# A change to a kernel

A Trainium2 kernel in raw Bass. Each change is traced through the code before it is run; then its result is given, and at the end why.

## The inputs

From the reference program:

~~~python
kernel_name = 'mk_perceiver_d2_seqx_r4_c3dc92'
~~~

The reference program's inputs, by name, type and shape:

~~~text
x: float32 [1, 128, 512]
ctx_2048: float32 [1, 12544, 512]
itok_BxS_0_1023: int32 [1, 128]
L0_xattn_W_kvc: float32 [512, 128]
L0_xattn_W_dq: float32 [512, 192]
L0_xattn_W_uq: float32 [192, 2048]
L0_xattn_W_qr: float32 [192, 1024]
L0_xattn_W_uk: float32 [128, 2048]
L0_xattn_W_kr: float32 [128, 64]
L0_xattn_W_uv: float32 [128, 2048]
L0_xattn_W_o: float32 [2048, 512]
L0_attn_proj_w: float32 [512, 512]
L0_attn_proj_b: float32 [512]
L0_attn_qkv_w: float32 [1536, 512]
L0_attn_qkv_b: float32 [1536]
L0_attn_attn_out_w: float32 [512, 512]
L0_attn_attn_out_b: float32 [512]
L0_attn_ln_g: float32 [512]
L0_attn_ln_b: float32 [512]
L0_attn_in_proj_w: float32 [2048, 512]
L0_attn_conv_w: float32 [1024, 4]
L0_attn_conv_b: float32 [1024]
L0_attn_x_proj_w: float32 [160, 1024]
L0_attn_dt_proj_w: float32 [1024, 128]
L0_attn_dt_proj_b: float32 [1024]
L0_attn_A_log: float32 [1024, 16]
L0_attn_D: float32 [1024]
L0_attn_out_proj_w: float32 [512, 1024]
L0_ffn_w1: float32 [1408, 512]
L0_ffn_w2: float32 [1408, 512]
L0_ffn_w3: float32 [512, 1408]
L1_xattn_wq: float32 [512, 512]
L1_xattn_bq: float32 [512]
L1_xattn_wkv: float32 [1024, 512]
L1_xattn_bkv: float32 [1024]
L1_xattn_wp: float32 [512, 512]
L1_xattn_bp: float32 [512]
L1_attn_wq_a: float32 [512, 384]
L1_attn_q_a_ln_w: float32 [384]
L1_attn_wq_b: float32 [384, 3072]
L1_attn_wkv_a: float32 [512, 192]
L1_attn_kv_a_ln_w: float32 [128]
L1_attn_wkv_b: float32 [128, 4096]
L1_attn_wo: float32 [2048, 512]
L1_ffn_router_w: float32 [32, 512]
L1_ffn_e_bias: float32 [32]
L1_ffn_W_gate: float32 [32, 512, 256]
L1_ffn_W_up: float32 [32, 512, 256]
L1_ffn_W_down: float32 [32, 256, 512]
L1_ffn_shared_gate: float32 [512, 512]
L1_ffn_shared_up: float32 [512, 512]
L1_ffn_shared_down: float32 [512, 512]
~~~

## The kernel

This version passes the check below. Parts that the changes do not touch are left out, as marked.

~~~python
from contextlib import ExitStack
import numpy as np
import concourse.bass as bass
from concourse import mybir
ALU = mybir.AluOpType
ACT = mybir.ActivationFunctionType
# ... lines 7 to 12 stand in the diff
KC = D // P
H = 16
LK = 12544
WIN = 9
TB = 8
NB = P // TB
WK = WIN * TB
# ... lines 20 to 24 left out
NE = 32
CAP = 5
# ... lines 27 to 36 stand in the diff
             kb=36736, s=42496, pT=32128, ocT=34176, ohT=38784)
L0A_W = dict(proj=21888, qkv=23936, ao=30080, inp=32128, xp=40320, dt=41600, out=42624, rows=46720)
L0A_T = dict(hT=16896, qkT=17408, v=18432, p=18944, pT=19968, cT=20992, ao=16896,
             u=17408, sz=18456, uc=19480, dl=20504, ud=21528, Bb=22552, Cb=24600, dA=26648,
# ... lines 41 to 53 stand in the diff
class Steps:
    def __init__(self, sem, names):
        names = " ".join(names[:LAST]).split()
        self.sem, self.names, self.n = sem, names, 0
# ... lines 58 to 79 left out
DVE_STEPS = [
    "idx xn0 xT0 qc0 qn0 qr0 qa0 g0 g2 g4 g6 g8 kc kr krT kb sub0 P0 PT0 oc oh0 x1",
# ... lines 82 to 88 stand in the diff
def build(nc, A, out):
    with ExitStack() as st:
        def sb(name, shape, dt=F32):
            return st.enter_context(nc.sbuf_tensor(name, shape, dt))
# ... lines 93 to 98 stand in the diff
        cst = sb("cst", [P, 721])
        ones = sb("ones", [P, P])
        cols = sb("cols", [P, 204])
# ... lines 102 to 108 left out
        pk = st.enter_context(nc.psum_tensor("pk", [P, 8, 512], F32))
        ident = cst[:, 0:128]
        ropeT = cst[:, 128:256]
        before = cst[:, 256:384]
# ... lines 113 to 116 left out
        def R(off, *shape, rows=P):
            n = 1
            for s in shape:
                n *= s
            v = big[0:rows, off:off + n]
            if len(shape) == 1:
                return v
            names = "abcd"[:len(shape)]
# ... lines 125 to 130 stand in the diff
        pool_s = Steps(sem("pool_steps"), POOL_STEPS)
        dve_chain = sem("dve_chain")
        act_chain = sem("act_chain")
        var_ready = sem("var_ready")
        rstd_ready = sem("rstd_ready")
        consts_set = sem("consts_set")
        gathered = sem("gathered")
# ... lines 138 to 155 stand in the diff
        loop_chain = sem("loop_chain")
        gu_done = sem("gate_up_done")
        eg_done = sem("expert_exp_done")
        h_done = sem("expert_h_done")
        hT_done = sem("expert_h_turned")
        hTc_done = sem("expert_hT_copied")
        dn_done = sem("expert_down_done")
        L = loads
        block = st.enter_context(nc.Block())
        @block.sync
        def _(sp):
            def load(dst, name, group):
                sp.dma_start(dst, A[name]).then_inc(L[group], 16)
# ... lines 169 to 186 left out
            if LAST >= 2:
# ... lines 188 to 196 left out
                load(R(w["w3"], 5632), "w3", "w3")
            if LAST >= 4:
                sp.wait_ge(*dve_s["x2"])
# ... lines 200 to 234 stand in the diff
                load(R(w["sg"], 2048), "sgw", "shared")
# ... lines 236 to 251 stand in the diff
        @block.gpsimd
        def _(pool):
# ... lines 254 to 270 left out
            if LAST >= 2:
# ... lines 272 to 275 left out
                for c in range(DC):
# ... lines 277 to 283 left out
                    nc.gpsimd.tensor_tensor(dm, dl[:, c, :].unsqueeze(1).broadcast_to([P, NS, P]),
                                            eA.unsqueeze(2).broadcast_to([P, NS, P]),
                                            ALU.mult).then_inc(*pool_s.done(f"dm{c}"))
            if LAST >= 3:
# ... lines 288 to 293 stand in the diff
            if LAST >= 6:
                inverse_root(7, 8)
        @block.tensor
        def _(pe):
            mm = nc.tensor.matmul
# ... lines 299 to 312 left out
            def project(bank, w, x, n, kcs, n0=0, start=True, stop=True):
                for c in range(kcs):
                    m = mm(pk[:, bank, 0:n], x[:, c, :], w[:, c, n0:n0 + n],
                           start=(start and c == 0), stop=(stop and c == kcs - 1),
                           skip_group_check=not (start and stop))
# ... lines 318 to 351 left out
            qn = R(t["qn"], H, P)
# ... lines 353 to 394 left out
            qa, qr, krT = R(t["qa"], NB, P), R(t["qr"], NB, P), R(t["krT"], WIN, P)
# ... lines 396 to 407 left out
            pT, kb = R(t["pT"], NB, P, rows=WK), R(t["kb"], NB, P, rows=WK)
# ... lines 409 to 422 left out
            if LAST >= 2:
# ... lines 424 to 429 left out
                hT = R(t["hT"], KC, P)
# ... lines 431 to 446 left out
                pT = R(t["pT"], 8, P)
# ... lines 448 to 504 left out
            if LAST >= 4:
                w, t = L1X_W, L1X_T
                pe.wait_ge(*dve_s["wq4"])
                wq, wp = R(w["wq"], KC, D), R(w["wp"], KC, D)
# ... lines 509 to 511 left out
                m.then_inc(*pe_s.done("wqT4"))
# ... lines 513 to 515 left out
                m.then_inc(*pe_s.done("wpT4"))
                pe.wait_ge(*dve_s["wqT4"])
                turn_x(4, 0)
# ... lines 519 to 549 stand in the diff
                def unit(u, i, first=False, last=False, prev=None):
                    n_ = i * 8 + u
# ... lines 552 to 616 stand in the diff
                unit(0, 0, first=True)
                with pe.Fori(0, STEPS - 1) as i:
# ... lines 619 to 623 left out
                turn_w, weigh, pt = values(8, STEPS - 1)
                pe.wait_ge(exp_done, 8 * STEPS)
# ... lines 626 to 631 left out
                pe.wait_ge(*dve_s["o4"])
                for c in range(KC):
                    m = turn(pk[:, 0, c * P:(c + 1) * P], xn[:, c * P:(c + 1) * P])
                m.then_inc(*pe_s.done("oT4"))
                pe.wait_ge(*dve_s["oT4"])
                project(1, R(w["wq"], KC, D), xT, D, KC).then_inc(*pe_s.done("y4"))
            if LAST >= 5:
# ... lines 639 to 646 stand in the diff
                ql = R(t["ql"], 3, P)
                for c in range(3):
                    m = turn(pk[:, 3, c * P:(c + 1) * P], ql[:, c, :])
# ... lines 650 to 652 left out
                turn(pk[:, 4, P:2 * P], R(t["kpe"], P)).then_inc(*pe_s.done("kT5"))
                pe.wait_ge(*dve_s["kT5"])
                qlT = R(t["qlT"], 3, P)
                project_T(0, R(w["qbn"], 3, 2048), qlT, H, 3).then_inc(*pe_s.done("qn5"))
                project_T(4, R(w["qbp"], 3, 2048), qlT, H, 3).then_inc(*pe_s.done("qp5"))
# ... lines 658 to 663 stand in the diff
                    m = mm(pk[:, 4 + b, :], ckT[:, 0, :], R(w["kbv"], 2048)[:, b * 512:(b + 1) * 512], start=True, stop=True)
                m.then_inc(*pe_s.done("v5"))
                pe.wait_ge(*dve_s["kn5"])
                pe.wait_ge(*act_s["kn5"])
                qn, qp, kn = R(t["qn"], H, P), R(t["qp"], H, P), R(t["kn"], H, P)
# ... lines 669 to 681 left out
                v, pT = R(t["v"], H, P), R(t["kn"], H, P)
# ... lines 683 to 689 left out
            if LAST >= 6:
# ... lines 691 to 693 left out
                pe.wait_ge(L["shared"], 96)
                project(1, R(w["router"], KC, NE), xT, NE, KC).then_inc(*pe_s.done("rt6"))
                project_T(3, R(w["sg"], KC, D), xT, 4, KC).then_inc(*pe_s.done("sg6"))
                project_T(4, R(w["su"], KC, D), xT, 4, KC).then_inc(*pe_s.done("su6"))
                pe.wait_ge(*dve_s["sg6"])
                project(7, R(w["sd"], KC, D), R(t["sgt"], KC, P), D, KC, stop=False).then_inc(*pe_s.done("sd6"))
# ... lines 700 to 706 stand in the diff
                    m.then_inc(gu_done, 1)
                def down(e, s, final=False):
                    hh = R(t["hh"] + (s % 2) * 256, 2, P)
                    hT = R(t["hT"] + (s % 2) * 256, 2, P)
                    pe.wait_ge(h_done, e + 1)
                    for c in range(2):
# ... lines 713 to 719 stand in the diff
                    m.then_inc(dn_done, 1)
                pe.wait_ge(L["ring0"], 16)
                gate_up(0, 0)
                n = NE // SLOTS
                with pe.Fori(0, n - 1) as i:
                    for s in range(SLOTS):
                        e = i * SLOTS + s
                        if s < SLOTS - 1:
                            pe.wait_ge(L[f"ring{s + 1}"], i * 16 + 16)
# ... lines 729 to 739 left out
        def _(act):
            def copy(dst, src):
                return nc.scalar.activation(dst, src, ACT.Copy)
# ... lines 743 to 768 left out
            if LAST >= 2:
# ... lines 770 to 785 left out
                for c in range(DC):
                    act.wait_ge(*pool_s[f"dm{c}"])
                    dA = R(t["dA"] + (c % 2) * 2048, 2048)
                    nc.scalar.activation(dA, dA, ACT.Exp, scale=-1.0).then_inc(*act_s.done(f"dA{c}"))
            if LAST >= 3:
# ... lines 791 to 793 left out
                nc.scalar.activation(e[:, 1024:FF], pk[:, 2, 0:384], ACT.Sigmoid, scale=-1.0).then_inc(*act_s.done("e3"))
            if LAST >= 4:
                t = L1X_T
                act.wait_ge(*pe_s["wqT4"])
# ... lines 798 to 810 stand in the diff
                    for hh in range(4):
# ... lines 812 to 837 stand in the diff
                two("kn5", t["kn"], 0).then_inc(*act_s.done("kn5"))
                two("v5", t["v"], 4).then_inc(*act_s.done("v5"))
                act.wait_ge(*dve_s["sub5"])
                p5 = R(t["p"], 2048)
                nc.scalar.activation(p5, p5, ACT.Exp, scale=float(192.0 ** -0.5)).then_inc(*act_s.done("P5"))
                two("PT5", t["kn"], 4).then_inc(*act_s.done("PT5"))
                two("o5", t["qn"], 0).then_inc(*act_s.done("o5"))
            if LAST >= 6:
# ... lines 846 to 851 left out
                eg = R(t["eg"], 2, 256)
                hT = R(t["hT"], 2, 256)
# ... lines 854 to 872 left out
        def _(dve):
            V = nc.vector
            n_chain = [0]
            def link(ins):
                n_chain[0] += 1
                ins.then_inc(dve_chain, 1)
                dve.wait_ge(dve_chain, n_chain[0])
            def step(ins, name):
                ins.then_inc(*dve_s.done(name))
                dve.wait_ge(*dve_s[name])
# ... lines 883 to 896 left out
            def bc(ap, *shape):
                return ap.broadcast_to(list(shape))
# ... lines 899 to 921 left out
                m = V.tensor_copy(R(t["qa"], NB, H, TB)[:, :, 4 * b:4 * b + 4, :].rearrange("p b h t -> p h b t"),
                                  pk[:, 2 + b, :].rearrange("p (h b t) -> p h b t", h=4, b=NB))
# ... lines 924 to 997 left out
                step(V.tensor_copy(R(t["pT"], 2, 512), pk[:, 0:2, :]), "PT1")
# ... lines 999 to 1098 left out
                step(V.tensor_tensor(xres[:, :], pk[:, 6, :], xres[:, :], ALU.add), "x3")
            if LAST >= 4:
                w, t = L1X_W, L1X_T
                def fake_quant(parts, k, name):
# ... lines 1103 to 1111 left out
                    for j, a in enumerate(parts):
                        m = V.tensor_scalar(a, a, MAGIC, 127.0, ALU.subtract, ALU.min)
                    link(m)
# ... lines 1115 to 1127 stand in the diff
                layernorm(4, xres[:, :], xn[:, :], None)
# ... lines 1129 to 1196 stand in the diff
                    dve.wait_ge(corr_done, i * 8 + u)
                    V.tensor_tensor(O[:, h4, :], O[:, h4, :], bc(M[:, 3, h4].unsqueeze(2), P, 4, VW), ALU.mult).then_inc(o_scaled, 1)
                def take_sum(u, i):
                    g = (u - 1) % 4
                    h4 = slice(4 * g, 4 * g + 4)
                    dve.wait_ge(pv_done, i * 8 + u)
                    dve.wait_ge(o_scaled, i * 8 + u)
                    V.tensor_tensor(O[:, h4, :], pk[:, 5, 0:4 * VW].rearrange("p (h d) -> p h d", h=4), O[:, h4, :], ALU.add).then_inc(o_done, 1)
                unit(0, 0, first=True)
                with dve.Fori(0, STEPS - 1) as i:
                    for u in range(1, 8):
                        unit(u, i)
# ... lines 1209 to 1219 stand in the diff
                dve.wait_ge(*pe_s["oT4"])
                step(V.tensor_copy(xT[:, :, :].rearrange("p a b -> p (a b)"), pk[:, 0, :]), "oT4")
                dve.wait_ge(*pe_s["y4"])
                link(V.tensor_tensor(xres[:, :], pk[:, 1, :], xres[:, :], ALU.add))
                step(V.tensor_tensor(xres[:, :], xres[:, :], R(w["rows"] + D, D), ALU.add), "x4")
# ... lines 1225 to 1231 left out
            if LAST >= 5:
                w, t = L1A_W, L1A_T
                link(V.bn_stats(bn[:, :], xres[:, :]))
                link(V.bn_aggr(sc[:, 8:10], bn[:, :]))
                V.tensor_scalar(var[:, 5:6], sc[:, 9:10], 1e-5, None, ALU.add).then_inc(var_ready, 1)
# ... lines 1237 to 1243 stand in the diff
                dve.wait_ge(*pe_s["ckv5"])
                link(V.tensor_copy(ckv, pk[:, 2, 0:256]))
# ... lines 1246 to 1253 left out
                step(V.scalar_tensor_tensor(out=ql, in0=ql, scalar=rstd[:, 6:7], in1=R(t["rows"], 384), op0=ALU.mult, op1=ALU.mult), "ql5")
                link(V.scalar_tensor_tensor(out=ckv[:, 0:P], in0=ckv[:, 0:P], scalar=rstd[:, 7:8], in1=R(t["rows"] + 384, P), op0=ALU.mult, op1=ALU.mult))
                link(V.tensor_tensor(ckv[:, P:2 * P], ckv[:, P:2 * P], ropet, ALU.mult))
                c2 = R(t["ckv"] + P, 2, 64)
                step(V.tensor_tensor(R(t["kpe"], 2, 64), bc(c2[:, 0:1, :], P, 2, 64), bc(c2[:, 1:2, :], P, 2, 64), ALU.add), "kpe5")
                dve.wait_ge(*pe_s["qlT5"])
                link(V.tensor_copy(R(t["qlT"], 384), pk[:, 3, 0:384]))
                dve.wait_ge(*pe_s["kT5"])
                step(V.tensor_copy(R(t["kT"], 256), pk[:, 4, 0:256]), "kT5")
                two("qn5", t["qn"], 0, key="qn5")
                dve.wait_ge(*pe_s["qp5"])
                step(V.tensor_tensor(R(t["qp"], H, P), pk[:, 4:8, :].rearrange("p b (h t) -> p (b h) t", h=4),
                                     bc(ropeT.unsqueeze(1), P, H, P), ALU.mult), "qp5")
# ... lines 1267 to 1285 left out
            if LAST >= 6:
# ... lines 1287 to 1293 left out
                sm = t["sm"]
# ... lines 1295 to 1298 left out
                link(V.tensor_tensor(biased, score, R(w["eb"], NE), ALU.add))
# ... lines 1300 to 1303 left out
                g1, g2, g3, gs = (R(sm + 128 + 8 * k, 8) for k in range(4))
# ... lines 1305 to 1332 left out
                sgt = R(t["sgt"], 512)
# ... lines 1334 to 1336 left out
                eg = R(t["eg"], 2, 256)
                hh = R(t["hh"], 2, 256)
# ... lines 1339 to 1362 left out
def kernel(**inputs):
    import concourse.bacc as bacc
    from concourse.bass_utils import run_bass_kernel_spmd as run
    I = {k: np.asarray(v) for k, v in inputs.items()}
    cc = np.concatenate
# ... lines 1368 to 1427 left out
    dn = I[p + "W_down"].reshape(NE, 2, P, 512).transpose(0, 2, 1, 3).reshape(NE, P, 1024)
# ... lines 1429 to 1433 left out
    A = {k: nc.dram_tensor("in_" + k, v.shape, mybir.dt.from_np(v.dtype), kind="ExternalInput").ap() for k, v in a.items()}
# ... lines 1435 to 1438 left out
~~~

## The check

Each version is built for the chip and then run in the instruction-level simulator with its race detector on. The run must end, and the outputs must be finite and agree with the reference within bounds. A version can fail by a data race, a semaphore race, a deadlock, NaN or inf, wrong values, a read of memory that it has not written, or a refusal by the build. The simulator fills memory that was never written with NaN and refuses most reads of bytes that still belong to an earlier tile. The race detector takes semaphore waits and drains, with what follows from them, as order. Queue order serves between TensorE's matmuls and transposes, except in the row-tile case below; on another engine it does not order a compute instruction's write after an earlier compute instruction's read, whatever the distance. It also counts as data races, when nothing orders them, two engines on one PSUM bank and 32-partition quadrant, reads included; two matmuls from different row tiles of one tiling mode into one bank and quadrant; and two Pool instructions in which different Q7 cores both read or both write the same 16 partitions, the cores being counted from each operand's start partition. A wait on an engine's compute instruction covers its earlier compute instructions. Most reads of SBUF or PSUM bytes last written under another tensor's name are refused, padding included.

## Change 1, to the kernel above

~~~diff
--- before.py
+++ after.py
@@ -7,6 +7,9 @@
 F32 = mybir.dt.float32
 I32 = mybir.dt.int32
 U32 = mybir.dt.uint32
+F32R = mybir.dt.float32r
+BF16 = mybir.dt.bfloat16
+F16 = mybir.dt.float16
 AX = mybir.AxisListType.X
 P = 128
 D = 512
@@ -27,10 +30,13 @@
 TA, TBB = 4, 3
 STEP = (TA + TBB) * P
 STEPS = LK // STEP
-VW = 33
+VW = 97
+VL = 65
 MAGIC = 12582912.0
 NEG = 1.0e30
 LAST = 6
+SPLITS = [[], [0], [1], [2, 3], [0], [1], [2], [3]]
+SHIFT = 15
 L0X_W = dict(dq=0, uq=768, qr=4864, uk=8960, kr=11008, kvc=11136, uv=11648, wo=13696)
 L0X_T = dict(g=32128, gT=36736, g2=41344, qn=42496, qr=44544, qa=46592,
              kcT=768, kcb=8320, kr=1920, krT=3072, krm=4864, vm=6016, vneg=7168,
@@ -41,13 +47,14 @@
              dB=32128, h=34176, hc=36224)
 FFN_W = dict(w1=0, w2=5632, w3=11264)
 FFN_T = dict(t=16896, e=16896, h=18304)
-L1X_W = dict(kv=35840, wq=39936, wp=41984, rows=44032, ctxA=45056, ctxB=47104)
-L1X_T = dict(kA=18944, kB=20992, vA=22528, vB=24640, pT=26224, p=27248, qz=31344, o=33392, m=33920)
-L1A_W = dict(qa=0, qbn=1536, qbp=7680, kva=13824, kbk=14848, kbv=16896, wo=18944)
-L1A_T = dict(ql=27136, qlT=27520, ckv=27904, kT=28160, kpe=28416, p=28544, qn=30592, qp=32640,
-             kn=34688, v=36736, rows=38784)
-MOE_W = dict(ring=0, router=41344, sg=41472, su=43520, sd=45568, eb=47616)
-MOE_T = dict(msk=18944, big=20032, sm=23200, eg=24000, hh=24512, hT=25024, sgt=25536)
+L1X_W = dict(raw_kv=33536, wq=42752, wp=44800, rows=46848, ctx=40704)
+L1X_T = dict(v=11264, vf=16696, p=17720, pT=21816, o=22840, m=24392, qf=11264, ql=11776)
+L1X_R = dict(k=0, qs=7168, qh=12288, wh=25344, wl=29440, chA=33536, clA=35584, chB=37632, clB=39168)
+L1A_W = dict(qa=25344, qbn=26880, qbp=33024, kva=39168, kbk=0, kbv=2048, wo=4096)
+L1A_T = dict(ql=12288, qlT=12672, ckv=13056, kT=13312, kpe=13568, p=13696, qn=15744, qp=17792,
+             kn=19840, v=21888, rows=23936)
+MOE_W = dict(ring=25344, router=41344, sg=41472, su=43520, sd=45568, eb=47616)
+MOE_T = dict(msk=12288, big=13376, sm=15424, eg=16000, hh=16512, hT=17024, sgt=17536)
 BIG = 48768
 SLOT = 3072
 SLOTS = 4
@@ -82,7 +89,7 @@
     "xn1 xT1 h1 qk1 v1 sub1 P1 PT1 c1 ao1 xn2 xT2 u2 conv2 dtbc2 dlin2 sp2 delta2 Bb2 Cb2 "
     "hc0 hc1 hc2 hc3 hc4 hc5 hc6 hc7 y2s y2 x2",
     "abs3 quant3 xn3 xT3 h3 x3",
-    "wq4 wqT4 wpT4 xn4 xT4 q4 o4 oT4 x4",
+    "kv4 wq4 wqT4 wpT4 xn4 xT4 q4 o4 oT4 x4",
     "xn5 xT5 ql5 kpe5 kT5 qn5 qp5 kn5 v5 sub5 P5 PT5 o5 x5",
     "xn6 xT6 sel6 sg6 x6"]
 POOL_STEPS = ["dm0 dm1 dm2 dm3 dm4 dm5 dm6 dm7"]
@@ -93,6 +100,18 @@
         def sem(name):
             return st.enter_context(nc.semaphore(name))
         big = sb("big", [P, BIG])
+        base = nc.sbuf_base - 4 * BIG
+        def half_tensor(name, off, *shape):
+            return nc.alloc_sbuf_tensor_at(name, [P, *shape], F32R, offset=base + 4 * off)
+        r = L1X_R
+        k_stack = [half_tensor("k_stack_a", r["k"], 4, 2, TA * P),
+                   half_tensor("k_stack_b", r["k"] + 8 * TA * P, 4, 2, TBB * P)]
+        q_stack = half_tensor("q_stack", r["qs"], H, 2, P)
+        q_h = half_tensor("q_h", r["qh"], 4, P)
+        wkv_h = half_tensor("wkv_h", r["wh"], KC, 2 * D)
+        wkv_l = half_tensor("wkv_l", r["wl"], KC, 2 * D)
+        ctx_h = [half_tensor("ctx_h_a", r["chA"], KC, TA * P), half_tensor("ctx_h_b", r["chB"], KC, TBB * P)]
+        ctx_l = [half_tensor("ctx_l_a", r["clA"], KC, TA * P), half_tensor("ctx_l_b", r["clB"], KC, TBB * P)]
         xres = sb("xres", [P, D])
         xn = sb("xn", [P, D])
         xT = sb("xT", [P, KC, P])
@@ -125,6 +144,9 @@
             return v.rearrange(f"p ({' '.join(names)}) -> p {' '.join(names)}",
                                **dict(zip(names, shape)))
         rows0 = R(L0A_W["rows"], 4 * D)
+        vs_parts = [R(L1X_T["v"], TA * H * VW // 2).bitcast(BF16).rearrange("p (a b c) -> p a b c", a=TA, b=H),
+                    R(L1X_T["v"] + TA * H * VW // 2, TBB * H * VW // 2).bitcast(BF16).rearrange("p (a b c) -> p a b c", a=TBB, b=H)]
+        pT_parts = R(L1X_T["pT"], 1024).bitcast(F16).rearrange("p (a b c d) -> p a b c d", a=2, b=2, c=4)
         pe_s = Steps(sem("pe_steps"), PE_STEPS)
         act_s = Steps(sem("act_steps"), ACT_STEPS)
         dve_s = Steps(sem("dve_steps"), DVE_STEPS)
@@ -138,18 +160,24 @@
         gathered2 = sem("gathered2")
         loads = {n: sem("ld_" + n) for n in (
             "x cst seg l0x_a l0x_b l0x_c l0x_d l0x_o small l0a_a l0a_b l0a_c l0a_d w1 w2 w3 l1x_w l1x_kv "
-            "ctxA ctxB l1a_q l1a_k l1a_o shared ring0 ring1 ring2 ring3").split()}
+            "ctx l1a_q l1a_k l1a_o shared ring0 ring1 ring2 ring3").split()}
         stored = sem("stored")
         s_done = sem("scores_done")
         k_done = sem("k_projected")
         k_copied = sem("k_copied")
+        k_upper = sem("k_upper_written")
         v_done = sem("v_projected")
-        v_copied = sem("v_copied")
+        v_summed = sem("v_summed")
+        v_split = sem("v_split")
+        ctx_upper = sem("ctx_upper_written")
+        ctx_split = sem("ctx_split")
+        pool_chain = sem("pool_chain")
         exp_done = sem("weights_done")
         negm_done = sem("max_done")
         corr_done = sem("correction_done")
         t_done = sem("weights_turned")
-        t_copied = [sem("turned_copied_dve"), sem("turned_copied_act")]
+        t_upper = sem("turned_upper_written")
+        t_copied = sem("turned_split")
         pv_done = sem("values_summed")
         o_scaled = sem("sum_scaled")
         o_done = sem("sum_taken")
@@ -200,35 +228,32 @@
                 w = L1X_W
                 load(R(w["wq"], 2048), "wq", "l1x_w")
                 load(R(w["wp"], 2048), "wp", "l1x_w")
-                load(R(w["kv"], 4096), "wkv", "l1x_kv")
+                load(R(w["raw_kv"], 4096), "wkv", "l1x_kv")
                 sp.dma_start(R(w["rows"], 1024), A["rows4"].broadcast_to([P, 1024])).then_inc(L["l1x_kv"], 16)
-                def ctx_tile(buf, off, start, tiles, group):
-                    n = tiles * P
-                    sp.dma_start(R(off, KC, n), A["ctxT"][:, :, bass.ds(start, n)]).then_inc(L[group], 16)
-                ctx_tile("A", w["ctxA"], 0, TA, "ctxA")
-                ctx_tile("B", w["ctxB"], TA * P, TBB, "ctxB")
-                sp.wait_ge(v_done, 4)
-                ctx_tile("A", w["ctxA"], STEP, TA, "ctxA")
-                sp.wait_ge(*dve_s["x3"])
+                raw = R(w["ctx"], KC, TA * P)
+                def ctx_tile(start, tiles):
+                    sp.dma_start(raw[:, :, 0:tiles * P], A["ctxT"][:, :, bass.ds(start, tiles * P)]).then_inc(L["ctx"], 16)
+                ctx_tile(0, TA)
+                sp.wait_ge(ctx_split, 4)
+                ctx_tile(TA * P, TBB)
+                with sp.Fori(1, STEPS) as i:
+                    sp.wait_ge(ctx_split, i * 8)
+                    ctx_tile(i * STEP, TA)
+                    sp.wait_ge(ctx_split, i * 8 + 4)
+                    ctx_tile(i * STEP + TA * P, TBB)
+            if LAST >= 5:
+                sp.wait_ge(k_done, 8 * (STEPS - 1) + 8)
                 w = L1A_W
-                if LAST >= 5:
-                    load(R(w["qa"], 1536), "qa5", "l1a_q")
-                    load(R(w["qbn"], 6144), "qbn", "l1a_q")
-                    load(R(w["qbp"], 6144), "qbp", "l1a_q")
-                    load(R(w["kva"], 1024), "kva", "l1a_k")
-                    load(R(w["kbk"], 2048), "kbk", "l1a_k")
-                    load(R(w["kbv"], 2048), "kbv", "l1a_k")
-                with sp.Fori(1, STEPS - 1) as i:
-                    sp.wait_ge(k_done, i * 8)
-                    ctx_tile("B", L1X_W["ctxB"], i * STEP + TA * P, TBB, "ctxB")
-                    sp.wait_ge(v_done, i * 7 + 4)
-                    ctx_tile("A", L1X_W["ctxA"], i * STEP + STEP, TA, "ctxA")
-                sp.wait_ge(k_done, (STEPS - 1) * 8)
-                ctx_tile("B", L1X_W["ctxB"], (STEPS - 1) * STEP + TA * P, TBB, "ctxB")
+                load(R(w["qa"], 1536), "qa5", "l1a_q")
+                load(R(w["kva"], 1024), "kva", "l1a_q")
+                load(R(w["qbn"], 6144), "qbn", "l1a_q")
+                load(R(w["qbp"], 6144), "qbp", "l1a_q")
             if LAST >= 5:
                 sp.wait_ge(*dve_s["x4"])
-                load(R(L1A_W["wo"], 8192), "wo5", "l1a_o")
                 sp.dma_start(R(L1A_T["rows"], D), A["rows5"].broadcast_to([P, D])).then_inc(L["l1a_k"], 16)
+                load(R(w["kbk"], 2048), "kbk", "l1a_k")
+                load(R(w["kbv"], 2048), "kbv", "l1a_k")
+                load(R(w["wo"], 8192), "wo5", "l1a_o")
             if LAST >= 6:
                 w = MOE_W
                 load(R(w["router"], 128), "router", "shared")
@@ -236,16 +261,16 @@
                 load(R(w["su"], 2048), "suw", "shared")
                 load(R(w["sd"], 2048), "sdw", "shared")
                 sp.dma_start(R(w["eb"], NE), A["ebias"].broadcast_to([P, NE])).then_inc(L["shared"], 16)
-                sp.wait_ge(*pe_s["v5"])
+                sp.wait_ge(*pe_s["qp5"])
                 for s in range(SLOTS):
-                    sp.dma_start(R(s * SLOT, SLOT), A["moe"][s]).then_inc(L[f"ring{s}"], 16)
+                    sp.dma_start(R(MOE_W["ring"] + s * SLOT, SLOT), A["moe"][s]).then_inc(L[f"ring{s}"], 16)
                 sp.wait_ge(*dve_s["x5"])
                 sp.dma_start(R(MOE_T["msk"], 1088), A["moec"].broadcast_to([P, 1088])).then_inc(L["shared"], 16)
                 moe = A["moe"]
                 with sp.Fori(1, NE // SLOTS) as i:
                     for s in range(SLOTS):
                         sp.wait_ge(dn_done, i * SLOTS + (s + 1 - SLOTS))
-                        sp.dma_start(R(s * SLOT, SLOT), moe[bass.ds(i * SLOTS + s, 1)].rearrange("a p n -> (a p) n")).then_inc(L[f"ring{s}"], 16)
+                        sp.dma_start(R(MOE_W["ring"] + s * SLOT, SLOT), moe[bass.ds(i * SLOTS + s, 1)].rearrange("a p n -> (a p) n")).then_inc(L[f"ring{s}"], 16)
             sp.wait_ge(*dve_s[f"x{LAST}"])
             sp.dma_start(out, xres[:, :]).then_inc(stored, 16)
             sp.wait_ge(stored, 16)
@@ -288,6 +313,48 @@
                 inverse_root(3, 3)
             if LAST >= 4:
                 inverse_root(4, 4)
+                raw = R(L1X_W["ctx"], KC, TA * P)
+                tiles = (TA, TBB)
+                vf = R(L1X_T["vf"], 2, 512)
+                def ctx_lower(half, c, before_):
+                    n = tiles[half] * P
+                    pool.wait_ge(ctx_upper, before_ + 1)
+                    nc.gpsimd.tensor_tensor(ctx_l[half][:, c, :], raw[:, c, 0:n], ctx_h[half][:, c, :].bitcast(F32),
+                                            ALU.subtract).then_inc(ctx_split, 1)
+                def v_parts(half, kt, buf, before_):
+                    one = ones[:, 0:32].unsqueeze(1).broadcast_to([P, H, 32])
+                    v3 = vs_parts[half][:, kt, :, :]
+                    x = vf[:, buf, :].rearrange("p (h d) -> p h d", h=H)
+                    pool.wait_ge(v_summed, before_ + 1)
+                    nc.gpsimd.tensor_tensor(v3[:, :, 0:32], x, one, ALU.mult).then_inc(pool_chain, 1)
+                    pool.wait_ge(pool_chain, before_ * 3 + 1)
+                    nc.gpsimd.tensor_tensor(x, x, v3[:, :, 0:32], ALU.subtract).then_inc(pool_chain, 1)
+                    pool.wait_ge(pool_chain, before_ * 3 + 2)
+                    nc.gpsimd.tensor_tensor(v3[:, :, 33:65], x, one, ALU.mult).then_inc(pool_chain, 1)
+                    pool.wait_ge(pool_chain, before_ * 3 + 3)
+                    nc.gpsimd.tensor_tensor(v3[:, :, 65:97], x, v3[:, :, 33:65], ALU.subtract).then_inc(v_split, 1)
+                pool.wait_ge(*dve_s["q4"])
+                for c in range(KC):
+                    ctx_lower(0, c, c)
+                for c in range(KC):
+                    ctx_lower(1, c, 4 + c)
+                for g in range(4):
+                    v_parts(0, g, g % 2, g)
+                def unit(u, i, last=False):
+                    half, g = u // 4, u % 4
+                    nxt = 1 - half
+                    if not last:
+                        for c in SPLITS[u]:
+                            ctx_lower(half, c, i * 8 + (8 + 4 * half + c))
+                    if not (last and half == 1) and g < tiles[nxt]:
+                        v_parts(nxt, g, u % 2, i * 7 + (4 + u if u < 4 else 3 + u))
+                unit(0, 0)
+                with pool.Fori(0, STEPS - 1) as i:
+                    for u in range(1, 8):
+                        unit(u, i)
+                    unit(0, i + 1)
+                for u in range(1, 8):
+                    unit(u, STEPS - 1, last=True)
             if LAST >= 5:
                 inverse_root(5, 5)
                 inverse_root(6, 6, 2)
@@ -519,31 +586,27 @@
                 pe.wait_ge(*dve_s["xT4"])
                 pe.wait_ge(*dve_s["wpT4"])
                 project_T(1, R(t["p"], KC, D), xT, 4, KC).then_inc(*pe_s.done("q4"))
-                pe.wait_ge(L["l1x_kv"], 32)
-                wkv = R(w["kv"], KC, 2 * D)
-                ctxs = (R(w["ctxA"], KC, TA * P), R(w["ctxB"], KC, TBB * P))
-                kTs = (R(t["kA"], KC, TA * P), R(t["kB"], KC, TBB * P))
-                vs = (R(t["vA"], TA, H, VW), R(t["vB"], TBB, H, VW))
-                qz = R(t["qz"], H, P)
-                pT = (R(t["pT"], 4, P), R(t["pT"] + 512, 4, P))
                 pr = (R(t["p"], 4, 512), R(t["p"] + 2048, 4, 512))
                 tiles = (TA, TBB)
                 def k_part(half, g):
                     n = tiles[half] * P
+                    gs = slice(g * P, (g + 1) * P)
                     for c in range(KC):
-                        m = mm(pk[:, 4, 0:n], wkv[:, c, g * P:(g + 1) * P], ctxs[half][:, c, :],
-                               start=(c == 0), stop=(c == KC - 1))
+                        for j, (a, b) in enumerate(((wkv_h, ctx_h), (wkv_l, ctx_h), (wkv_h, ctx_l))):
+                            m = mm(pk[:, 4, 0:n], a[:, c, gs], b[half][:, c, :],
+                                   start=(c == 0 and j == 0), stop=(c == KC - 1 and j == 2))
                     m.then_inc(k_done, 1)
                 def v_part(half, kt):
+                    ks = slice(kt * P, (kt + 1) * P)
                     for c in range(KC):
-                        m = mm(pk[:, 4, :], ctxs[half][:, c, kt * P:(kt + 1) * P], wkv[:, c, D:2 * D],
-                               start=(c == 0), stop=(c == KC - 1))
+                        for j, (a, b) in enumerate(((ctx_h, wkv_h), (ctx_h, wkv_l), (ctx_l, wkv_h))):
+                            m = mm(pk[:, 4, :], a[half][:, c, ks], b[:, c, D:2 * D],
+                                   start=(c == 0 and j == 0), stop=(c == KC - 1 and j == 2))
                     m.then_inc(v_done, 1)
-                pe.wait_ge(L["ctxA"], 16)
+                pe.wait_ge(ctx_split, 4)
                 for g in range(4):
                     if g:
-                        pe.wait_ge(k_copied, g)
-                        pe.wait_ge(v_copied, g)
+                        pe.wait_ge(v_summed, g)
                     k_part(0, g)
                     pe.wait_ge(k_copied, g + 1)
                     v_part(0, g)
@@ -552,65 +615,62 @@
                     half, g = u // 4, u % 4
                     nt = tiles[half]
                     turn_w, weigh, pt = values(*(prev or (u, i)))
+                    nxt = 1 - half
+                    project_next = not (last and half == 1)
+                    if project_next:
+                        if u == 0:
+                            pe.wait_ge(ctx_split, i * 8 + 8)
+                        if u == 4:
+                            pe.wait_ge(ctx_split, i * 8 + 12)
+                        pe.wait_ge(v_summed, i * 7 + (4 + u if u < 4 else 3 + u))
+                        pe.wait_ge(k_copied, n_ + 4)
+                        k_part(nxt, g)
                     if not first:
                         pe.wait_ge(exp_done, n_)
                         turn_w(0)
                         turn_w(1)
-                    else:
-                        pe.wait_ge(*dve_s["q4"])
-                    if u == 0:
-                        pe.wait_ge(v_copied, i * 7 + 4)
-                        pe.wait_ge(k_copied, i * 8 + 4)
-                    if u == 4:
-                        pe.wait_ge(k_copied, i * 8 + 8)
-                        pe.wait_ge(v_copied, i * 7 + 7)
+                    if last and u == 4:
+                        pe.wait_ge(k_copied, n_ + 4)
                     for hh in range(4):
-                        r = 64 * (hh // 2)
-                        m = mm(pk[:, hh, 0:nt * P], qz[r:r + 64, 4 * g + hh, :], kTs[half][r:r + 64, g, :],
-                               start=True, stop=True)
+                        for j in range(2):
+                            m = mm(pk[:, hh, 0:nt * P], q_stack[:, 4 * g + hh, j, :], k_stack[half][:, g, hh // 2, :],
+                                   start=(j == 0), stop=(j == 1))
                     m.then_inc(s_done, 1)
                     if not first:
+                        if u == 1:
+                            pe.wait_ge(v_split, i * 7 + 4)
+                        if u == 5:
+                            pe.wait_ge(v_split, i * 7 + 7)
                         weigh(0)
                         turn_w(2)
-                    nxt = 1 - half
-                    project_next = not (last and half == 1)
-                    if project_next:
-                        if u == 0:
-                            pe.wait_ge(L["ctxB"], i * 16 + 16)
-                        if u == 4:
-                            pe.wait_ge(L["ctxA"], i * 16 + 32)
-                        pe.wait_ge(v_copied, i * 7 + (4 + u if u < 4 else 3 + u))
-                        k_part(nxt, g)
-                    if not first:
                         weigh(1)
                         if pt == 4:
                             turn_w(3)
-                            weigh(2)
                     if project_next and g < tiles[nxt]:
                         pe.wait_ge(k_copied, n_ + 5)
                         v_part(nxt, g)
                     if not first:
-                        weigh(pt - 1)
+                        for kt in range(2, pt):
+                            weigh(kt)
                 def values(u, i):
                     pu = (u - 1) % 8
                     half, g = pu // 4, pu % 4
                     n_ = i * 8 + (u - 1)
-                    db = n_ * 2
-                    ab = i * 12 + (2 * (u - 1) if u <= 4 else 8 + (u - 5))
+                    tb = i * 28 + (4 * (u - 1) if u <= 4 else 16 + 3 * (u - 5))
                     def turn_w(kt):
                         for hh in range(4):
                             m = turn(pk[:, 6 + kt % 2, hh * P:(hh + 1) * P], pr[pu % 2][:, hh, kt * P:(kt + 1) * P])
                         m.then_inc(t_done, 1)
                     def weigh(kt):
-                        if kt < 2:
-                            pe.wait_ge(t_copied[0], db + kt + 1)
-                        else:
-                            pe.wait_ge(t_copied[1], ab + kt - 1)
+                        pe.wait_ge(t_copied, tb + kt + 1)
                         if kt == 0:
                             pe.wait_ge(o_done, n_ + 1)
                         for hh in range(4):
-                            m = mm(pk[:, 5, hh * VW:(hh + 1) * VW], pT[kt % 2][:, hh, :], vs[half][:, kt, 4 * g + hh, :],
-                                   start=(kt == 0 and hh == 0), stop=(kt == tiles[half] - 1), skip_group_check=True)
+                            for j, cols_ in enumerate((VW, VL)):
+                                m = mm(pk[:, 5, hh * VW:hh * VW + cols_], pT_parts[:, kt % 2, j, hh, :],
+                                       vs_parts[half][:, kt, 4 * g + hh, 0:cols_],
+                                       start=(kt == 0 and hh == 0 and j == 0), stop=(kt == tiles[half] - 1),
+                                       skip_group_check=True)
                         if kt == tiles[half] - 1:
                             m.then_inc(pv_done, 1)
                     return turn_w, weigh, tiles[half]
@@ -639,8 +699,7 @@
                 w, t = L1A_W, L1A_T
                 turn_x(5, 0)
                 pe.wait_ge(*dve_s["xT5"])
-                pe.wait_ge(L["l1a_q"], 48)
-                pe.wait_ge(L["l1a_k"], 64)
+                pe.wait_ge(L["l1a_q"], 64)
                 project(1, R(w["qa"], KC, 384), xT, 384, KC).then_inc(*pe_s.done("ql5"))
                 project(2, R(w["kva"], KC, 256), xT, 256, KC).then_inc(*pe_s.done("ckv5"))
                 pe.wait_ge(*dve_s["ql5"])
@@ -658,6 +717,7 @@
                 pe.wait_ge(*dve_s["qn5"])
                 pe.wait_ge(*act_s["qn5"])
                 ckT = R(t["kT"], 2, P)
+                pe.wait_ge(L["l1a_k"], 48)
                 project_T(0, R(w["kbk"], 1, 2048), ckT, H, 1).then_inc(*pe_s.done("kn5"))
                 pe.wait_ge(*dve_s["qp5"])
                 for b in range(4):
@@ -700,7 +760,7 @@
                 pe.wait_ge(*dve_s["sel6"])
                 mm(pk[:, 2, 0:NE], before, R(t["sm"] + 64, NE), start=True, stop=True).then_inc(*pe_s.done("pos6"))
                 def gate_up(e, s):
-                    slot = R(s * SLOT, KC, 512)
+                    slot = R(MOE_W["ring"] + s * SLOT, KC, 512)
                     b = 5 + s % 2
                     for c in range(KC):
                         m = mm(pk[:, b, :], xT[:, c, :], slot[:, c, :], start=(c == 0), stop=(c == KC - 1))
@@ -713,7 +773,7 @@
                         m = turn(pk[:, s % 2, c * P:(c + 1) * P], hh[:, c, :])
                     m.then_inc(hT_done, 1)
                     pe.wait_ge(hTc_done, e + 1)
-                    dn = R(s * SLOT + 2048, 2, 512)
+                    dn = R(MOE_W["ring"] + s * SLOT + 2048, 2, 512)
                     for c in range(2):
                         m = mm(pk[:, 7, :], hT[:, c, :], dn[:, c, :], start=False, stop=(final and c == 1),
                                skip_group_check=True)
@@ -798,13 +858,33 @@
                 copy(R(t["p"], 4, 512)[:, 2:4], pk[:, 2:4, :]).then_inc(*act_s.done("wqT4"))
                 scale = float(32.0 ** -0.5)
                 pr = (R(t["p"], 4, 512), R(t["p"] + 2048, 4, 512))
-                pT = (R(t["pT"], 512), R(t["pT"] + 512, 512))
                 tiles = (TA, TBB)
                 M = R(t["m"], 5, 16)
-                def unit(u, i):
+                raw = R(L1X_W["ctx"], KC, TA * P)
+                def ctx_high(half, c):
+                    nc.scalar.activation(ctx_h[half][:, c, :], raw[:, c, 0:tiles[half] * P], ACT.Copy).then_inc(ctx_upper, 1)
+                def k_high(half, g, before_):
+                    n = tiles[half] * P
+                    act.wait_ge(k_done, before_ + 1)
+                    for tile, r in ((0, slice(0, 64)), (1, slice(64, 128))):
+                        m = nc.scalar.activation(k_stack[half][r, g, tile, :], pk[r, 4, 0:n], ACT.Identity,
+                                                 bias=cols[r, 72 + g:73 + g])
+                    m.then_inc(k_upper, 1)
+                def turned(u, i, kt):
+                    pu = (u - 1) % 8
+                    tb = i * 28 + (4 * (u - 1) if u <= 4 else 16 + 3 * (u - 5))
+                    if kt < tiles[pu // 4]:
+                        act.wait_ge(t_done, tb + kt + 1)
+                        copy(pT_parts[:, kt % 2, 0, :, :].rearrange("p a b -> p (a b)"), pk[:, 6 + kt % 2, :]).then_inc(t_upper, 1)
+                def unit(u, i, first=False, last=False, prev=None):
                     n_ = i * 8 + u
                     half, g = u // 4, u % 4
                     n = tiles[half] * P
+                    if not (last and half == 1):
+                        k_high(1 - half, g, n_ + 4)
+                    if not first:
+                        for kt in range(4):
+                            turned(*(prev or (u, i)), kt)
                     act.wait_ge(negm_done, n_ + 1)
                     nc.scalar.activation(M[:, 3, 4 * g:4 * g + 4], M[:, 2, 4 * g:4 * g + 4], ACT.Exp,
                                          scale=scale).then_inc(corr_done, 1)
@@ -812,26 +892,32 @@
                         m = nc.scalar.activation(pr[u % 2][:, hh, 0:n], pk[:, hh, 0:n], ACT.Exp,
                                                  bias=M[:, 1, 4 * g + hh:4 * g + hh + 1], scale=scale)
                     m.then_inc(exp_done, 1)
-                def turned(u, i, kt):
-                    pu = (u - 1) % 8
-                    tb = i * 28 + (4 * (u - 1) if u <= 4 else 16 + 3 * (u - 5))
-                    if kt < tiles[pu // 4]:
-                        act.wait_ge(t_done, tb + kt + 1)
-                        copy(pT[kt % 2], pk[:, 6 + kt % 2, :]).then_inc(t_copied[1], 1)
-                unit(0, 0)
+                    if not last:
+                        for c in SPLITS[u]:
+                            if c == 0:
+                                act.wait_ge(L["ctx"], i * 32 + (48 + 16 * half))
+                                act.wait_ge(v_done, i * 7 + (4 if half == 0 else 7))
+                                act.wait_ge(k_done, i * 8 + (4 if half == 0 else 8))
+                            ctx_high(half, c)
+                act.wait_ge(L["ctx"], 16)
+                act.wait_ge(*dve_s["kv4"])
+                for c in range(KC):
+                    ctx_high(0, c)
+                act.wait_ge(L["ctx"], 32)
+                for c in range(KC):
+                    ctx_high(1, c)
+                act.wait_ge(L["small"], 32)
+                for g in range(4):
+                    k_high(0, g, g)
+                unit(0, 0, first=True)
                 with act.Fori(0, STEPS - 1) as i:
-                    for u in range(1, 9):
-                        turned(u, i, 2)
-                        if u < 8:
-                            unit(u, i)
-                        else:
-                            unit(0, i + 1)
-                        turned(u, i, 3)
+                    for u in range(1, 8):
+                        unit(u, i)
+                    unit(0, i + 1, prev=(8, i))
                 for u in range(1, 8):
-                    turned(u, STEPS - 1, 2)
-                    unit(u, STEPS - 1)
-                    turned(u, STEPS - 1, 3)
-                turned(8, STEPS - 1, 2)
+                    unit(u, STEPS - 1, last=True)
+                for kt in range(4):
+                    turned(8, STEPS - 1, kt)
             if LAST >= 5:
                 t = L1A_T
                 two("qn5", t["qn"], 0).then_inc(*act_s.done("qn5"))
@@ -1115,13 +1201,17 @@
                     for j, a in enumerate(parts):
                         m = V.tensor_scalar(a, a, -127.0, sc[:, k + n + j:k + n + j + 1], ALU.max, ALU.mult)
                     step(m, name)
+                dve.wait_ge(L["l1x_kv"], 32)
+                raw_kv = R(w["raw_kv"], KC, 2 * D)
+                link(V.tensor_copy(wkv_h[:, :, :], raw_kv))
+                step(V.tensor_tensor(wkv_l[:, :, :], raw_kv, wkv_h[:, :, :].bitcast(F32), ALU.subtract), "kv4")
                 dve.wait_ge(L["l1x_w"], 32)
                 wq, wp = R(w["wq"], KC, D), R(w["wp"], KC, D)
                 fake_quant([wq[:, j, :] for j in range(KC)] + [wp[:, j, :] for j in range(KC)], 64, "wq4")
                 dve.wait_ge(*pe_s["wqT4"])
                 V.tensor_copy(R(t["p"], 2, 512), pk[:, 0:2, :])
                 dve.wait_ge(*act_s["wqT4"])
-                link(V.memset(R(t["qz"], 2048), 0.0))
+                link(V.memset(q_stack[:, :, :, :].rearrange("p a b c -> p (a b c)").bitcast(F32), 0.0))
                 step(V.memset(R(t["o"], H * VW), 0.0), "wqT4")
                 dve.wait_ge(*pe_s["wpT4"])
                 step(V.tensor_copy(R(w["wq"], 4, 512), pk[:, 4:8, :]), "wpT4")
@@ -1129,68 +1219,85 @@
                 fake_quant([xn[:, :]], 16, "xn4")
                 copy_xT(4, 0)
                 dve.wait_ge(*pe_s["q4"])
-                qz = R(t["qz"], 4, 4, P)
+                qf, ql = R(t["qf"], 4, P), R(t["ql"], 4, P)
+                link(V.tensor_tensor(qf, pk[:, 1, :].rearrange("p (m t) -> p m t", m=4),
+                                     bc(cols[:, 68:72].unsqueeze(2), P, 4, P), ALU.add))
+                link(V.tensor_copy(q_h[:, :, :], qf))
+                link(V.tensor_tensor(ql, qf, q_h[:, :, :].bitcast(F32), ALU.subtract))
                 for hh in range(4):
-                    r = slice(32 * hh, 32 * hh + 32)
-                    m = V.tensor_tensor(qz[r, :, hh, :], pk[r, 1, :].rearrange("p (m t) -> p m t", m=4),
-                                        bc(cols[r, 68:72].unsqueeze(2), 32, 4, P), ALU.add)
+                    src = slice(32 * hh, 32 * hh + 32)
+                    for r0 in (32 * (hh % 2), 64 + 32 * (hh % 2)):
+                        for j, x in enumerate((q_h[src, :, :].bitcast(F32), ql[src, :, :])):
+                            m = V.tensor_copy(q_stack[r0:r0 + 32, hh:H:4, j, :], x)
                 link(m)
-                vs = (R(t["vA"], TA, H, VW), R(t["vB"], TBB, H, VW))
-                V.memset(vs[0][:, :, :, 32:33].rearrange("p a b c -> p a (b c)"), 1.0)
-                V.memset(vs[1][:, :, :, 32:33].rearrange("p a b c -> p a (b c)"), 1.0)
-                kTs = (R(t["kA"], KC, TA * P), R(t["kB"], KC, TBB * P))
+                for vp in vs_parts:
+                    for kt in range(vp.shape[1]):
+                        m = V.memset(vp[:, kt, :, 32:33].rearrange("p a b -> p (a b)"), 1.0)
+                link(m)
                 M = R(t["m"], 5, 16)
                 V.memset(M[:, 4, :], 0.0).then_inc(o_done, 1)
                 step(V.memset(M[:, 0, :], -3.0e38), "q4")
-                dve.wait_ge(L["l1x_kv"], 32)
-                bv = R(w["rows"], H, 32)
-                pT = (R(t["pT"], 512), R(t["pT"] + 512, 512))
+                bv = R(w["rows"], 512)
+                vf = R(t["vf"], 2, 512)
                 O = R(t["o"], H, VW)
                 scale = float(32.0 ** -0.5)
                 tiles = (TA, TBB)
-                def k_copy(half, g, before_):
+                def k_low(half, g, before_):
                     n = tiles[half] * P
-                    dve.wait_ge(k_done, before_ + 1)
-                    V.tensor_scalar(kTs[half][:, g, :], pk[:, 4, 0:n], cols[:, 72 + g:73 + g], None, ALU.add).then_inc(k_copied, 1)
-                def v_copy(half, kt, before_):
+                    dve.wait_ge(k_upper, before_ + 1)
+                    for tile, src, dst in ((0, slice(0, 64), slice(64, 128)), (1, slice(64, 128), slice(0, 64))):
+                        m = V.scalar_tensor_tensor(out=k_stack[half][dst, g, tile, :], in0=pk[src, 4, 0:n],
+                                                   scalar=cols[src, 72 + g:73 + g],
+                                                   in1=k_stack[half][src, g, tile, :].bitcast(F32),
+                                                   op0=ALU.add, op1=ALU.subtract)
+                    m.then_inc(k_copied, 1)
+                def v_sum(buf, before_, same_buffer=False):
                     dve.wait_ge(v_done, before_ + 1)
-                    V.tensor_tensor(vs[half][:, kt, :, 0:32], pk[:, 4, :].rearrange("p (h d) -> p h d", h=H), bv,
-                                    ALU.add).then_inc(v_copied, 1)
+                    if not isinstance(before_, int) or before_ >= 2:
+                        dve.wait_ge(v_split, before_ if same_buffer else before_ - 1)
+                    V.tensor_tensor(vf[:, buf, :], pk[:, 4, :], bv, ALU.add).then_inc(v_summed, 1)
                 for g in range(4):
-                    k_copy(0, g, g)
-                    v_copy(0, g, g)
+                    k_low(0, g, g)
+                    v_sum(g % 2, g)
                 def unit(u, i, last=False, first=False, prev=None):
                     n_ = i * 8 + u
                     half, g = u // 4, u % 4
                     n = tiles[half] * P
                     h4 = slice(4 * g, 4 * g + 4)
+                    nxt = 1 - half
+                    project_next = not (last and half == 1)
+                    if project_next:
+                        k_low(nxt, g, n_ + 4)
                     if not first:
-                        copy_turned(*(prev or (u, i)))
+                        turned_low(*(prev or (u, i)), 0)
+                        turned_low(*(prev or (u, i)), 1)
                     dve.wait_ge(s_done, n_ + 1)
                     V.tensor_reduce(M[:, 4, h4], pk[:, 0:4, 0:n], AX, ALU.max).then_inc(loop_chain, 1)
                     dve.wait_ge(loop_chain, n_ * 4 + 1)
                     V.tensor_tensor(M[:, 4, h4], M[:, 4, h4], M[:, 0, h4], ALU.max).then_inc(loop_chain, 1)
                     dve.wait_ge(loop_chain, n_ * 4 + 2)
                     V.tensor_tensor(M[:, 2, h4], M[:, 0, h4], M[:, 4, h4], ALU.subtract).then_inc(loop_chain, 1)
-                    V.tensor_scalar(M[:, 1, h4], M[:, 4, h4], -scale, None, ALU.mult).then_inc(negm_done, 1)
+                    V.tensor_scalar(M[:, 1, h4], M[:, 4, h4], -scale, SHIFT * float(np.log(2.0)), ALU.mult,
+                                    ALU.add).then_inc(negm_done, 1)
                     dve.wait_ge(loop_chain, n_ * 4 + 3)
                     V.tensor_copy(M[:, 0, h4], M[:, 4, h4]).then_inc(loop_chain, 1)
                     dve.wait_ge(loop_chain, n_ * 4 + 4)
                     if not first:
+                        turned_low(*(prev or (u, i)), 2)
+                        turned_low(*(prev or (u, i)), 3)
+                    if project_next and g < tiles[nxt]:
+                        v_sum(u % 2, i * 7 + (4 + u if u < 4 else 3 + u), same_buffer=(u == 4))
+                    if not first:
                         scale_sum(*(prev or (u, i)))
-                    nxt = 1 - half
-                    project_next = not (last and half == 1)
-                    if project_next:
-                        k_copy(nxt, g, n_ + 4)
-                    if project_next and g < tiles[nxt]:
-                        v_copy(nxt, g, i * 7 + (4 + u if u < 4 else 3 + u))
-                    if not first:
                         take_sum(*(prev or (u, i)))
-                def copy_turned(u, i):
+                def turned_low(u, i, kt):
+                    pu = (u - 1) % 8
                     tb = i * 28 + (4 * (u - 1) if u <= 4 else 16 + 3 * (u - 5))
-                    for kt in range(2):
-                        dve.wait_ge(t_done, tb + kt + 1)
-                        V.tensor_copy(pT[kt % 2], pk[:, 6 + kt % 2, :]).then_inc(t_copied[0], 1)
+                    if kt < tiles[pu // 4]:
+                        dve.wait_ge(t_upper, tb + kt + 1)
+                        V.tensor_tensor(pT_parts[:, kt % 2, 1, :, :].rearrange("p a b -> p (a b)"), pk[:, 6 + kt % 2, :],
+                                        pT_parts[:, kt % 2, 0, :, :].rearrange("p a b -> p (a b)"),
+                                        ALU.subtract).then_inc(t_copied, 1)
                 def scale_sum(u, i):
                     g = (u - 1) % 4
                     h4 = slice(4 * g, 4 * g + 4)
@@ -1209,11 +1316,14 @@
                     unit(0, i + 1, prev=(8, i))
                 for u in range(1, 8):
                     unit(u, STEPS - 1, last=True)
-                copy_turned(8, STEPS - 1)
+                for kt in range(4):
+                    turned_low(8, STEPS - 1, kt)
                 scale_sum(8, STEPS - 1)
                 take_sum(8, STEPS - 1)
                 dve.wait_ge(o_done, 8 * STEPS + 1)
                 link(V.reciprocal(sc[:, 16:32], O[:, :, 32]))
+                link(V.tensor_tensor(O[:, :, 33:65], O[:, :, 33:65], O[:, :, 65:97], ALU.add))
+                link(V.tensor_tensor(O[:, :, 0:32], O[:, :, 0:32], O[:, :, 33:65], ALU.add))
                 link(V.tensor_tensor(xn[:, :].rearrange("p (h d) -> p h d", h=H), O[:, :, 0:32],
                                      bc(sc[:, 16:32].unsqueeze(2), P, H, 32), ALU.mult))
                 fake_quant([xn[:, :]], 32, "o4")
@@ -1237,7 +1347,7 @@
                 dve.wait_ge(rstd_ready, 6)
                 step(V.tensor_scalar(xn[:, :], xres[:, :], sc[:, 8:9], rstd[:, 5:6], ALU.subtract, ALU.mult), "xn5")
                 copy_xT(5, 0)
-                dve.wait_ge(L["l1a_k"], 64)
+                dve.wait_ge(L["l1a_k"], 48)
                 ql, ckv, kpe = R(t["ql"], 384), R(t["ckv"], 256), R(t["kpe"], P)
                 dve.wait_ge(*pe_s["ql5"])
                 link(V.tensor_copy(ql, pk[:, 1, 0:384]))
~~~

### Trace

1. Hunks in order.
   - Dtypes; VW=97, VL=65, SPLITS, SHIFT; new L1X, L1A and MOE offset maps; step `kv4`.
   - F32R tensors laid over `big`; BF16 and F16 views `vs_parts`, `pT_parts`; new semaphores.
   - Sync: one raw ctx buffer, later layer-1 loads, MoE ring moved to 25344.
   - Pool: `ctx_lower`, `v_parts`.
   - PE: three-product projections, stacked scores, split `weigh`, l1a waits 64 and 48.
   - ACT: `ctx_high`, `k_high`, upper half of turned weights. DVE: `kv4`, `q_stack`, `k_low`, `v_sum`, `turned_low`, final sums.

2. Layout in floats. k_stack takes 4096+3072, 0..7168; q_stack 4096 to 11264; v takes 3104+2328 to 16696; vf to 17720; p to 21816; pT to 22840; o is 16·97=1552 to 24392; m to 24472. wkv_h 25344..29440, wkv_l to 33536, chA to 35584, clA to 37632, chB to 39168, clB to 40704, ctx to 42752, wq to 44800, wp to 46848, rows to 47872. The only overlaps are qf, ql and q_h with v, and raw_kv with chA and clA. All of it stays inside BIG.

3. Do the overlaps race or mix names? `ctx_high` follows `act.wait_ge(*dve_s["kv4"])`, after the last read of raw_kv. The ones memset follows `link(m)` on the q_stack copies, and Pool waits `dve_s["q4"]` before writing v. The v bytes under q_h are rewritten through `big` before use: columns 0:32, 33:65 and 65:97 by Pool, 32 by the memset. Closed.

4. Head algebra. Tile 0 holds high rows 0..63 and low rows 64..127; tile 1 the reverse. For hh=3, q goes to rows 32..63 and 96..127; tile 1 has head 3's high part at 96..127 and its low part at 32..63. Other rows are zero from the memset. j=0 and j=1 add q_h and ql. Correct.

5. Raw ctx buffer, STEPS=12544/896=14. Loads raise `ctx` to 16 (A0), 32 (B0), 48 (A1). Sync waits `ctx_split` 4 before B0, 8i before A(i), 8i+4 before B(i). Pool gives 8 in the prologue and 8 a step, so A1 starts at 8, B1 at 12. ACT at u=1 of step i waits 32i+48, at u=4 32i+64; i=12 gives 448 = 28·16. Only one load is in flight, since each split needs the previous load whole. Closed.

6. May `ctx_high` overwrite operands PE still reads? `v_done` at u=1 is 7i+4 and `k_done` 8i+4: exactly A(i)'s projections. At u=4 they are 7i+7 and 8i+8: B(i)'s. Pool's low write follows `ctx_upper`. PE waits `ctx_split` 8i+8 at u=0 and 8i+12 at u=4, matching B(i) and A(i+1). Closed.

7. Removed `pe.wait_ge(*dve_s["q4"])`: could the scores overwrite bank 1 while DVE reads it, or use q_stack early? PE waits `ctx_split` 4, and Pool raises that only after q4. Covered transitively.

8. Bank 4. `k_part` waits `v_summed` (4 at start, 5, 6, 7, 7 at u=4, 8) and `k_copied` n+4. `k_high` (ACT) is followed by `k_low` after `k_upper`; `v_part` waits `k_copied` n+5. No two engines meet there. In the last step, u=4 of step 13 waits 108+4=112, the total. k_stack rewrites wait on `k_done` of a matmul behind the scores that read that half on PE.

9. vf buffers. Order is 0,1,0,1, then u0→0, u1→1, u2→0, u4→0, u5→1. At u=4 the previous user is the preceding index, and `same_buffer` waits `v_split` at before. Elsewhere before−1 covers index before−2. `pool_chain` counts 3 per part; waits 3b+1, 3b+2, 3b+3 agree. All Pool operands begin at partition 0, so the cores stay in their own partitions.

10. vs WAR: at u=0 Pool rewrites kt=0 of the half whose unit 7 is still being weighed. PE issues weigh(0) and weigh(1) before that `v_part`, and Pool is behind `v_done` through DVE. kt=2 is rewritten at u=2, long after. New reads wait `v_split` 7i+4 at u=1, 7i+7 at u=5. Closed.

11. Turned weights. Units 0–3 give 4, units 4–7 give 3: 28 a step, and tb for u=8 is 25. turn_w(2) follows weigh(0), which waited `t_copied` tb+1, so bank 6 and pT slot 0 are free; turn_w(3) follows weigh(1). DVE reads the bank after ACT's `t_upper`. Bank 5 uses 388 columns with a single start; the later groups overwrite where bits are clear, as the Trainium skill's PSUM page describes for groups on disjoint columns.

12. Can the waits close a cycle? In a unit PE runs k_part, turns 0 and 1, scores, weigh(0), turn 2. ACT runs k_high, then turned(0..3), then waits `negm_done`; DVE runs k_low, turned_low 0 and 1, then the maximum. Of this unit's DVE work turn 2 and 3 need only turned_low 0 and 1, and the `o_done` and `v_split` waits ahead of them are met by earlier units, so ACT reaches exp. ACT's u=4 wait for B(i+1) needs Pool's unit 3 splits, which need ACT unit 3 only. In the prologue `ctx_high(1)` precedes `k_high`, and its load needs four Pool splits. No cycle.

13. Values. SHIFT gives weights up to 2^15, below the F16 maximum, and cancels in the reciprocal of column 32. High, middle and low V columns are added at the end. One PSUM input per VectorE instruction, as the Trainium skill requires; no GPSIMD operand is in PSUM. The F32 zero memset viewed under F32R is a builder matter that no printed line decides.

14. Layer-1 loads. `k_done` 112 covers every projection read, v parts being issued earlier; qbp ends at 39168, where kva starts. `l1a_q` 64 is four loads; `l1a_k` 48 is rows5, kbk and kbv. kbk, kbv and wo (to 12288) follow x4. The ring, 25344..37632, follows `qp5`, the last reader of qbp. The MoE scratch `big` shrinks to 2048 and `sm` to 576; its widths stand in left-out lines. The visible uses reach sm+160.

15. Forecast: no fault is found in the printed lines. The riskiest access is Pool rewriting vs kt=0 while unit 7 is weighed; PE's weigh(0) before `v_part` closes it through `v_done` and `v_summed`. Residual risk lies in the shrunk MoE scratch and in the builder's view of F32R aliases. A pass is expected.

Verdict before the run: it passes the check (chance of passing: 79 in 100).

### Result

The version passed the check.

## Why change 1 passed

A near version was refused by the build:

~~~text
AssertionError: tensor_tensor on nc.gpsimd: max with in0 dt.float32, in1 dt.float32 and out dt.bfloat16 has no Pool-engine datapath: with a floating-point out the Pool engine runs only pow, or add, subtract and mult on floating-point inputs (neuron-cc: NCC_IBIR766 "the Pool engine only supports pow/add/subtract/mult for float TensorTensor", or NCC_IXCG966 / NCC_IXCG083 when in0 is a 32- or 64-bit integer); use nc.vector.tensor_tensor
  line 1545, in kernel: build(nc, A, out)
  line 277, in build: @block.gpsimd
  line 341, in _: v_parts(0, g, g % 2, g)
  line 328, in v_parts: nc.gpsimd.tensor_tensor(v3[:, :, 0:32], x, x, ALU.max).then_inc(pool_chain, 1)
~~~

From that version to this one:

~~~diff
--- before.py
+++ after.py
@@ -35,5 +35,5 @@
 MAGIC = 12582912.0
 NEG = 1.0e30
-LAST = 4
+LAST = 6
 SPLITS = [[], [0], [1], [2, 3], [0], [1], [2], [3]]
 SHIFT = 15
@@ -323,12 +323,13 @@
                                             ALU.subtract).then_inc(ctx_split, 1)
                 def v_parts(half, kt, buf, before_):
+                    one = ones[:, 0:32].unsqueeze(1).broadcast_to([P, H, 32])
                     v3 = vs_parts[half][:, kt, :, :]
                     x = vf[:, buf, :].rearrange("p (h d) -> p h d", h=H)
                     pool.wait_ge(v_summed, before_ + 1)
-                    nc.gpsimd.tensor_tensor(v3[:, :, 0:32], x, x, ALU.max).then_inc(pool_chain, 1)
+                    nc.gpsimd.tensor_tensor(v3[:, :, 0:32], x, one, ALU.mult).then_inc(pool_chain, 1)
                     pool.wait_ge(pool_chain, before_ * 3 + 1)
                     nc.gpsimd.tensor_tensor(x, x, v3[:, :, 0:32], ALU.subtract).then_inc(pool_chain, 1)
                     pool.wait_ge(pool_chain, before_ * 3 + 2)
-                    nc.gpsimd.tensor_tensor(v3[:, :, 33:65], x, x, ALU.max).then_inc(pool_chain, 1)
+                    nc.gpsimd.tensor_tensor(v3[:, :, 33:65], x, one, ALU.mult).then_inc(pool_chain, 1)
                     pool.wait_ge(pool_chain, before_ * 3 + 3)
                     nc.gpsimd.tensor_tensor(v3[:, :, 65:97], x, v3[:, :, 33:65], ALU.subtract).then_inc(v_split, 1)
~~~

The place most easily broken is the rounding of V to BF16 on the Pool engine. `v_parts` writes `v3[:, :, 0:32]` and `v3[:, :, 33:65]` as rounded copies of an F32 tile, through `nc.gpsimd.tensor_tensor`.

The near version wrote them as `tensor_tensor(v3[:, :, 0:32], x, x, ALU.max)`. The build refused that: with a floating-point out the Pool engine "runs only pow, or add, subtract and mult on floating-point inputs". The rule comes from the message. The message names the first call, reached from `v_parts(0, g, g % 2, g)`; the second `max`, on `v3[:, :, 33:65]`, has the same operand types and would likely be refused too (not run).

The passing version multiplies by `one = ones[:, 0:32].unsqueeze(1).broadcast_to([P, H, 32])` with `ALU.mult`, which the message lists as legal. The two residuals were already `ALU.subtract`. If `ones` holds 1.0, as its name says (its fill stands in left-out lines), the product is the value itself, rounded only by the BF16 write.

The same diff also moves `LAST` from 4 to 6, which runs the later layers; it has no part in the refusal. Ordering around these writes rests on `v_summed`, `pool_chain` and `v_split`, and the run found no race there.

On a chip. No chip run of this version is shown, and a pass in the simulator leaves that open.

The trace in hindsight. The forecast was right, but no step tested the ALU operation in `v_parts` against what Pool can run. Step 13 checks only memory: "no GPSIMD operand is in PSUM". That is true, yet the near version meets it as well and was refused for `ALU.max`; what separates the two is `ALU.mult` with `one`.

Step 10 holds. For kt=0, `weigh(0)` and `weigh(1)` precede `v_part`. kt=1 at u=1 and kt=2 at u=2 are rewritten after unit 7's sum, which PE finishes issuing at u=0; at u=2 the unit being weighed is u=1, of the other half.

The result settles the two doubts left open in steps 13 and 14 for the build and simulator: the F32R memset view, and the shrunk MoE scratch, whose widths stand in left-out lines.

To carry over. When a `tensor_tensor` with a floating-point output is put on the Pool engine, check each call's ALU operation as well as its memories: the build accepts pow there, and add, subtract and mult on floating-point inputs, and refuses `max`.
